# Second-layer FFN input normalisation moved from the Vector engine to the Scalar engine, with its shift computed on GpSimd

A Trainium2 kernel in raw Bass, reviewed for correctness before it was run.

## The reference

~~~python
import numpy as np
import jax
import jax.numpy as jnp
def _softmax(x, axis=-1):
    return jax.nn.softmax(x, axis=axis)
def _gelu(x):
    return jax.nn.gelu(x, approximate=True)
def _silu(x):
    return jax.nn.silu(x)
def _sigmoid(x):
    return jax.nn.sigmoid(x)
def _layernorm(x, axis=-1, eps=1e-05):
    m = jnp.mean(x, axis=axis, keepdims=True)
    v = jnp.var(x, axis=axis, keepdims=True)
    return (x - m) / jnp.sqrt(v + eps)
def _scatter_add(tgt, idx, src, axis=0):
    return tgt.at[idx].add(src)
def _segment_sum(src, seg, n):
    return jax.ops.segment_sum(src, seg, n)
kernel_name = 'mk_xattn_ffn_d2_seqx_r4_c03969'
def setup_inputs(seed: int=0):
    np.random.seed(seed)
    _w = jnp.asarray
    def _rec_inputs():
        import jax
        import jax.numpy as jnp
        _rk = jax.random.key(seed)
        x = -0.0002928 + 1 * jax.random.normal(jax.random.fold_in(_rk, 1), (64, 128, 256), jnp.float32)
        _lenS = 128 - jax.random.randint(jax.random.fold_in(_rk, 7), (64,), 0, max(1, 128 // 4) + 1, jnp.int32)
        _lenS2 = 128 - jax.random.randint(jax.random.fold_in(_rk, 8), (64,), 0, max(1, 128 // 4) + 1, jnp.int32)
        _ctx_1024P = jax.random.normal(jax.random.fold_in(_rk, 11), (64, 16, 256), jnp.float32)
        _ctx_1024c = jax.random.dirichlet(jax.random.fold_in(_rk, 511), 0.3 * jnp.ones((16,), jnp.float32), (64, 128))
        _ctx_1024t = jnp.einsum('bsk,bkd->bsd', _ctx_1024c, _ctx_1024P)
        _ctx_1024t = _ctx_1024t * jax.lax.rsqrt(jnp.mean(jnp.square(_ctx_1024t)) + 1e-12) * 0.953939
        ctx_1024 = -1.39393e-06 + 0.999914 * (_ctx_1024t + 0.3 * jax.random.normal(jax.random.fold_in(_rk, 611), (64, 128, 256), jnp.float32))
        return (x, ctx_1024)
    x, ctx_1024 = _rec_inputs()
    def _L0_xattn_setup():
        import jax, jax.numpy as jnp
        import numpy as np
        import math
        EPS = 1e-08
        LN_EPS = 1e-05
        B, S, E, NH = (2, 512, 256, 4)
        DH = E // NH
        def _mlstm_cell(q, k, v, igate_w, igate_b, fgate_w, fgate_b, out_w):
            Bq, Sq, Eq = q.shape
            if_in = jnp.concatenate([q, k, v], axis=-1)
            ig = jnp.einsum('bsf,hf->bsh', if_in, igate_w) + igate_b
            fg = jnp.einsum('bsf,hf->bsh', if_in, fgate_w) + fgate_b
            ig = jnp.transpose(ig, (0, 2, 1))[..., None]
            fg = jnp.transpose(fg, (0, 2, 1))[..., None]
            qh = q.reshape(Bq, Sq, NH, DH).transpose(0, 2, 1, 3)
            kh = k.reshape(Bq, Sq, NH, DH).transpose(0, 2, 1, 3)
            vh = v.reshape(Bq, Sq, NH, DH).transpose(0, 2, 1, 3)
            log_fg = jax.nn.log_sigmoid(fg)
            cs = jnp.cumsum(log_fg, axis=2)
            cs_shift = jnp.concatenate([jnp.zeros_like(cs[:, :, :1]), cs[:, :, :-1]], axis=2)
            logfg_mat = cs - jnp.swapaxes(cs_shift, -2, -1)
            ltr = jnp.tril(jnp.ones((Sq, Sq), dtype=bool))
            logfg_mat = jnp.where(ltr, logfg_mat, -jnp.inf)
            log_D = logfg_mat + jnp.swapaxes(ig, -2, -1)
            max_log_D = jnp.max(log_D, axis=-1, keepdims=True)
            D = jnp.exp(log_D - max_log_D)
            qk = jnp.einsum('bhsd,bhtd->bhst', qh, kh / math.sqrt(DH))
            C = qk * D
            sum_C_abs = jnp.abs(jnp.sum(C, axis=-1, keepdims=True))
            normaliser = jnp.maximum(sum_C_abs, jnp.exp(-max_log_D))
            C_norm = C / (normaliser + EPS)
            h = jnp.einsum('bhst,bhtd->bhsd', C_norm, vh)
            mean = jnp.mean(h, axis=-1, keepdims=True)
            var = jnp.mean((h - mean) ** 2, axis=-1, keepdims=True)
            h_norm = (h - mean) / jnp.sqrt(var + LN_EPS)
            scale = (1.0 + out_w).reshape(1, NH, 1, DH)
            h_norm = h_norm * scale
            return h_norm.transpose(0, 2, 1, 3).reshape(Bq, Sq, Eq)
        key = jax.random.key(seed)
        ks = jax.random.split(key, 7)
        std_g = math.sqrt(2.0 / (5.0 * 3 * E))
        return {'q': jax.random.normal(ks[0], (B, S, E), dtype=jnp.float32), 'k': jax.random.normal(ks[1], (B, S, E), dtype=jnp.float32), 'v': jax.random.normal(ks[2], (B, S, E), dtype=jnp.float32), 'igate_w': jax.random.normal(ks[3], (NH, 3 * E), dtype=jnp.float32) * std_g, 'igate_b': jax.random.normal(ks[4], (NH,), dtype=jnp.float32) * 0.1, 'fgate_w': jax.random.normal(ks[5], (NH, 3 * E), dtype=jnp.float32) * std_g, 'fgate_b': jnp.linspace(3.4, 6.0, NH, dtype=jnp.float32), 'out_w': jnp.zeros((E,), dtype=jnp.float32)}
    _L0_xattn_all = _L0_xattn_setup()
    _L0_xattn_in = {k: v for k, v in _L0_xattn_all.items() if k in ('igate_w', 'igate_b', 'fgate_w', 'fgate_b', 'out_w')}
    del _L0_xattn_all
    def _L0_ffn_setup():
        import jax, jax.numpy as jnp
        import numpy as np
        EPS = 1e-05
        @jax.custom_vjp
        def ste_quantize(w):
            scale = jnp.maximum(jnp.mean(jnp.abs(w)), EPS)
            return jnp.clip(jnp.round(w / scale), -1.0, 1.0)
        def _ste_fwd(w):
            return (ste_quantize(w), None)
        def _ste_bwd(_, g):
            return (g,)
        ste_quantize.defvjp(_ste_fwd, _ste_bwd)
        key = jax.random.key(seed)
        k1, k2 = jax.random.split(key)
        x = jax.random.normal(k1, (8, 2048, 256), dtype=jnp.float32)
        weight = jax.random.normal(k2, (256, 256), dtype=jnp.float32) * 0.02
        return {'x': x, 'weight': weight}
    _L0_ffn_all = _L0_ffn_setup()
    _L0_ffn_in = {k: v for k, v in _L0_ffn_all.items() if k in ('weight',)}
    del _L0_ffn_all
    def _L1_xattn_setup():
        import jax, jax.numpy as jnp
        import numpy as np
        EMBED_DIM = 256
        B, QL, KL = (4, 512, 512)
        key = jax.random.key(seed)
        k1, k2, k3, k4 = jax.random.split(key, 4)
        hidden_states = jax.random.normal(k1, (B, QL, EMBED_DIM), dtype=jnp.float32)
        decoder_hidden_states = jax.random.normal(k2, (B, KL, EMBED_DIM), dtype=jnp.float32)
        Wq = jax.random.normal(k3, (EMBED_DIM, EMBED_DIM), dtype=jnp.float32) * (1.0 / np.sqrt(EMBED_DIM))
        Wkv = jax.random.normal(k4, (EMBED_DIM, 2 * EMBED_DIM), dtype=jnp.float32) * (1.0 / np.sqrt(EMBED_DIM))
        return {'hidden_states': hidden_states, 'decoder_hidden_states': decoder_hidden_states, 'Wq': Wq, 'Wkv': Wkv}
    _L1_xattn_all = _L1_xattn_setup()
    _L1_xattn_in = {k: v for k, v in _L1_xattn_all.items() if k in ('Wq', 'Wkv')}
    del _L1_xattn_all
    def _L1_ffn_setup():
        import jax, jax.numpy as jnp
        import numpy as np
        HIDDEN = 256
        INNER = 1024
        def _weight_quant(w):
            scale = 1.0 / jnp.clip(jnp.mean(jnp.abs(w)), 1e-05)
            wq = jnp.clip(jnp.round(w * scale), -1.0, 1.0) / scale
            return w + jax.lax.stop_gradient(wq - w)
        def _act_quant(x):
            scale = 127.0 / jnp.clip(jnp.max(jnp.abs(x), axis=-1, keepdims=True), 1e-05)
            xq = jnp.clip(jnp.round(x * scale), -128.0, 127.0) / scale
            return x + jax.lax.stop_gradient(xq - x)
        def _bitlinear(x, w):
            return jnp.einsum('bsi,oi->bso', _act_quant(x), _weight_quant(w))
        key = jax.random.key(seed)
        k0, k1, k2, k3 = jax.random.split(key, 4)
        x = jax.random.normal(k0, (4, 512, HIDDEN), dtype=jnp.float32)
        w_gate = jax.random.normal(k1, (INNER, HIDDEN), dtype=jnp.float32) / np.sqrt(HIDDEN)
        w_up = jax.random.normal(k2, (INNER, HIDDEN), dtype=jnp.float32) / np.sqrt(HIDDEN)
        w_down = jax.random.normal(k3, (HIDDEN, INNER), dtype=jnp.float32) / np.sqrt(INNER)
        return {'x': x, 'w_gate': w_gate, 'w_up': w_up, 'w_down': w_down}
    _L1_ffn_all = _L1_ffn_setup()
    _L1_ffn_in = {k: v for k, v in _L1_ffn_all.items() if k in ('w_gate', 'w_up', 'w_down')}
    del _L1_ffn_all
    return {'x': x, 'ctx_1024': ctx_1024, 'L0_xattn_igate_w': _L0_xattn_in['igate_w'], 'L0_xattn_igate_b': _L0_xattn_in['igate_b'], 'L0_xattn_fgate_w': _L0_xattn_in['fgate_w'], 'L0_xattn_fgate_b': _L0_xattn_in['fgate_b'], 'L0_xattn_out_w': _L0_xattn_in['out_w'], 'L0_ffn_weight': _L0_ffn_in['weight'], 'L1_xattn_Wq': _L1_xattn_in['Wq'], 'L1_xattn_Wkv': _L1_xattn_in['Wkv'], 'L1_ffn_w_gate': _L1_ffn_in['w_gate'], 'L1_ffn_w_up': _L1_ffn_in['w_up'], 'L1_ffn_w_down': _L1_ffn_in['w_down']}
def reference(x, ctx_1024, L0_xattn_igate_w, L0_xattn_igate_b, L0_xattn_fgate_w, L0_xattn_fgate_b, L0_xattn_out_w, L0_ffn_weight, L1_xattn_Wq, L1_xattn_Wkv, L1_ffn_w_gate, L1_ffn_w_up, L1_ffn_w_down):
    import jax
    import jax.numpy as jnp
    def _L0_xattn_ref(q, k, v, igate_w, igate_b, fgate_w, fgate_b, out_w):
        import jax, jax.numpy as jnp
        import numpy as np
        import math
        EPS = 1e-08
        LN_EPS = 1e-05
        B, S, E, NH = (2, 512, 256, 4)
        DH = E // NH
        def _mlstm_cell(q, k, v, igate_w, igate_b, fgate_w, fgate_b, out_w):
            Bq, Sq, Eq = q.shape
            if_in = jnp.concatenate([q, k, v], axis=-1)
            ig = jnp.einsum('bsf,hf->bsh', if_in, igate_w) + igate_b
            fg = jnp.einsum('bsf,hf->bsh', if_in, fgate_w) + fgate_b
            ig = jnp.transpose(ig, (0, 2, 1))[..., None]
            fg = jnp.transpose(fg, (0, 2, 1))[..., None]
            qh = q.reshape(Bq, Sq, NH, DH).transpose(0, 2, 1, 3)
            kh = k.reshape(Bq, Sq, NH, DH).transpose(0, 2, 1, 3)
            vh = v.reshape(Bq, Sq, NH, DH).transpose(0, 2, 1, 3)
            log_fg = jax.nn.log_sigmoid(fg)
            cs = jnp.cumsum(log_fg, axis=2)
            cs_shift = jnp.concatenate([jnp.zeros_like(cs[:, :, :1]), cs[:, :, :-1]], axis=2)
            logfg_mat = cs - jnp.swapaxes(cs_shift, -2, -1)
            ltr = jnp.tril(jnp.ones((Sq, Sq), dtype=bool))
            logfg_mat = jnp.where(ltr, logfg_mat, -jnp.inf)
            log_D = logfg_mat + jnp.swapaxes(ig, -2, -1)
            max_log_D = jnp.max(log_D, axis=-1, keepdims=True)
            D = jnp.exp(log_D - max_log_D)
            qk = jnp.einsum('bhsd,bhtd->bhst', qh, kh / math.sqrt(DH))
            C = qk * D
            sum_C_abs = jnp.abs(jnp.sum(C, axis=-1, keepdims=True))
            normaliser = jnp.maximum(sum_C_abs, jnp.exp(-max_log_D))
            C_norm = C / (normaliser + EPS)
            h = jnp.einsum('bhst,bhtd->bhsd', C_norm, vh)
            mean = jnp.mean(h, axis=-1, keepdims=True)
            var = jnp.mean((h - mean) ** 2, axis=-1, keepdims=True)
            h_norm = (h - mean) / jnp.sqrt(var + LN_EPS)
            scale = (1.0 + out_w).reshape(1, NH, 1, DH)
            h_norm = h_norm * scale
            return h_norm.transpose(0, 2, 1, 3).reshape(Bq, Sq, Eq)
        return _mlstm_cell(q, k, v, igate_w, igate_b, fgate_w, fgate_b, out_w)
    def _L0_ffn_ref(x, weight):
        import jax, jax.numpy as jnp
        import numpy as np
        EPS = 1e-05
        @jax.custom_vjp
        def ste_quantize(w):
            scale = jnp.maximum(jnp.mean(jnp.abs(w)), EPS)
            return jnp.clip(jnp.round(w / scale), -1.0, 1.0)
        def _ste_fwd(w):
            return (ste_quantize(w), None)
        def _ste_bwd(_, g):
            return (g,)
        ste_quantize.defvjp(_ste_fwd, _ste_bwd)
        w_ternary = ste_quantize(weight)
        scale = jnp.maximum(jnp.mean(jnp.abs(weight)), EPS)
        return jnp.einsum('bsi,oi->bso', x, w_ternary * scale)
    def _L1_xattn_ref(hidden_states, decoder_hidden_states, Wq, Wkv):
        import jax, jax.numpy as jnp
        import numpy as np
        EMBED_DIM = 256
        B, QL, KL = (4, 512, 512)
        d = Wq.shape[0]
        scale = 1.0 / np.sqrt(d)
        query = hidden_states @ Wq
        kv = decoder_hidden_states @ Wkv
        key, value = jnp.split(kv, 2, axis=-1)
        scores = jnp.einsum('bqd,bkd->bqk', query, key) * scale
        w = jax.nn.softmax(scores, axis=-1)
        return jnp.einsum('bqk,bkd->bqd', w, value)
    def _L1_ffn_ref(x, w_gate, w_up, w_down):
        import jax, jax.numpy as jnp
        import numpy as np
        HIDDEN = 256
        INNER = 1024
        def _weight_quant(w):
            scale = 1.0 / jnp.clip(jnp.mean(jnp.abs(w)), 1e-05)
            wq = jnp.clip(jnp.round(w * scale), -1.0, 1.0) / scale
            return w + jax.lax.stop_gradient(wq - w)
        def _act_quant(x):
            scale = 127.0 / jnp.clip(jnp.max(jnp.abs(x), axis=-1, keepdims=True), 1e-05)
            xq = jnp.clip(jnp.round(x * scale), -128.0, 127.0) / scale
            return x + jax.lax.stop_gradient(xq - x)
        def _bitlinear(x, w):
            return jnp.einsum('bsi,oi->bso', _act_quant(x), _weight_quant(w))
        gate = jax.nn.silu(_bitlinear(x, w_gate))
        up = _bitlinear(x, w_up)
        return _bitlinear(gate * up, w_down)
    x = x + _L0_xattn_ref(_layernorm(x, axis=-1), ctx_1024, ctx_1024, L0_xattn_igate_w, L0_xattn_igate_b, L0_xattn_fgate_w, L0_xattn_fgate_b, L0_xattn_out_w)
    x = x + _L0_ffn_ref(_layernorm(x, axis=-1), L0_ffn_weight)
    x = x + _L1_xattn_ref(_layernorm(x, axis=-1), ctx_1024, L1_xattn_Wq, L1_xattn_Wkv)
    x = x + _L1_ffn_ref(_layernorm(x, axis=-1), L1_ffn_w_gate, L1_ffn_w_up, L1_ffn_w_down)
    return x
_drawn_inputs = setup_inputs
def setup_inputs(seed=0):
    import zlib
    import numpy as np
    out = dict(_drawn_inputs(seed))
    spreads = {'L0_xattn_out_w': (0.0, 0.1)}
    factors = {'L0_xattn_igate_b': 64.0}
    for name, (base, spread) in spreads.items():
        noise = np.random.default_rng([zlib.crc32(name.encode()), seed]).standard_normal(out[name].shape)
        drawn = base * np.exp(spread * noise) if base else spread * noise
        out[name] = jnp.asarray(drawn.astype(out[name].dtype))
    for name, factor in factors.items():
        out[name] = (out[name] * factor).astype(out[name].dtype)
    return out
~~~

## The kernel before

This version passed the check below.

Parts that the change does not touch are left out, as marked.

~~~python
from contextlib import ExitStack
import concourse.bass as bass
from concourse import mybir
P = 128
B = 64
E = 256
NH = 4
DH = E // NH
EC = E // P
GB = 4
NG = B // GB
INNER = 1024
IC = INNER // P
AUG = DH + 1
VG = E + 2 * NH + NH
BANKS = 8
SUM_BANK = (5, 0, 1, 5)
LN_EPS = 1e-5
NORM_EPS = 1e-8
Q_EPS = 1e-5
ROUND = 12582912.0
ALU = mybir.AluOpType
ACT = mybir.ActivationFunctionType
AX = mybir.AxisListType
# ... lines 25 to 27 left out
STAGES = ("GA", "T1", "F0", "DX", "MB", "QK", "T2", "SC", "UA", "WT", "UB", "O", "TQ", "VG", "TT")
NEW, MID, OLD = {"TQ", "TT", "VG"}, {"GA", "DX", "MB", "QK", "UA", "UB"}, {"T1", "F0", "T2", "SC", "WT", "O"}
USES = {"UA": 2, "UB": 2, "TT": 2, "GA": 1, "MB": 1}
def uses(groups):
    return [(s, i) for s in STAGES if any(s in g for g in groups) for i in range(USES.get(s, GB))]
FIRST, SECOND, BODY, NEXT, LAST = (uses(g) for g in ((NEW,), (NEW, MID), (NEW, MID, OLD), (MID, OLD), (OLD,)))
ROUNDS = len(BODY) // BANKS
# ... lines 35 to 47 left out
def build(nc, x, ctx_in, ig_w, ig_b, fg_w, fg_b, out_w, w0, wq, wkv, w_gate, w_up, w_down, out):
    rows_q = nc.dram_tensor("rows_q", [B, P, E], BF16, kind="Internal").ap()
    with ExitStack() as ctx:
        def sb(name, shape, dt=F32):
            return ctx.enter_context(nc.sbuf_tensor(name, shape, dt))
        def sem(name):
            return ctx.enter_context(nc.semaphore(name))
        ps = [ctx.enter_context(nc.psum_tensor(f"bank{k}", [P, 512], F32)) for k in range(BANKS)]
# ... lines 56 to 64 left out
        magic = sb("magic", [P, 1])
        zero = sb("zero", [P, 4])
        WX = sb("WX", [P, EC, VG])
        WGQ = sb("WGQ", [P, EC, 2 * NH])
        gate_bias = sb("gate_bias", [P, 2 * NH])
        GT = sb("GT", [P, EC, E])
        W0T = sb("W0T", [P, EC, E])
        WGU = sb("WGU", [P, EC, 2, INNER], BF16)
        WD = sb("WD", [P, IC, E], BF16)
# ... lines 74 to 104 left out
        hi_b = sb("hi_b", [96, 2, P], BF16)
        mid_b = sb("mid_b", [96, 2, P], BF16)
        mT = sb("mT", [16, P])
        D = sb("D", [P, GB, NH, P])
        C = sb("C", [P, GB, NH, P])
        us = sb("us", [P, GB, NH, AUG])
        usq = sb("usq", [P, GB, NH, DH])
        hvar = sb("hvar", [P, 16])
        hsum = sb("hsum", [P, 16])
        hn = sb("hn", [P, 16])
        he = sb("he", [P, 16])
        hv = sb("hv", [P, 16])
        hr = sb("hr", [P, 16])
        hh = sb("hh", [P, GB, E])
        x1 = sb("x1", [P, GB, E])
        x2 = sb("x2", [P, GB, E])
        x3 = sb("x3", [P, GB, E])
        nrm = sb("nrm", [P, GB, E])
        x1T = sb("x1T", [P, GB, E])
        x2T = sb("x2T", [P, GB, E])
        shift = sb("shift", [P, GB])
        negmax = sb("negmax", [P, GB])
        esum = sb("esum", [P, GB])
        einv = sb("einv", [P, GB])
        ew = sb("ew", [P, GB, P])
        ewT = sb("ewT", [P, GB, P])
        st = [sb(f"st{i}", [P, GB, 6]) for i in range(4)]
        mv = [sb(f"mv{i}", [P, GB, 2]) for i in range(4)]
        ve = [sb(f"ve{i}", [P, GB]) for i in range(4)]
        rs = [sb(f"rs{i}", [P, GB]) for i in range(4)]
        def flat(t):
            names = " ".join("abc"[:len(t.shape) - 1])
            return t[tuple(slice(None) for _ in t.shape)].rearrange(f"p {names} -> p ({names})")
        def rows(t, n, dt=F32):
            return flat(t).bitcast(dt).rearrange("p (r n) -> p r n", n=n) if dt != F32 else \
                flat(t).rearrange("p (r n) -> p r n", n=n)
        w_qk, w_qkT = x1T, hh
        w_raw = [x2T[:, 0:2, :], raw[:, :, :], rows(D, E), rows(C, E)]
        halves = rows(wtmp, E, BF16)
        w_tern = [wtern[:, 0:2, :], halves[:, 0:8, :], halves[:, 8:16, :], wtern[:, :, :]]
        full = [sem(f"full{k}") for k in range(BANKS)]
        clear = [sem(f"clear{k}") for k in range(BANKS)]
        wload = [sem(f"wload{i}") for i in range(8)]
        consts = sem("consts")
        sel0 = sem("sel0")
        wprep = sem("wprep")
        wpe = sem("wpe")
        sums = sem("sums")
        turned = sem("turned")
        wcopy = sem("wcopy")
        tern = sem("tern")
        ready = sem("ready")
        x_in = [sem(f"x_in{p}") for p in range(2)]
        c_in = [sem(f"c_in{p}") for p in range(2)]
        x_out = sem("x_out")
        stats = [sem(f"stats{i}") for i in range(4)]
        aggr = [sem(f"aggr{i}") for i in range(4)]
        veps = [sem(f"veps{i}") for i in range(4)]
        rstd = [sem(f"rstd{i}") for i in range(4)]
        qn_ready = sem("qn_ready")
        shift_ready = sem("shift_ready")
        mean_rstd = sem("mean_rstd")
        nrm_ready = [sem(f"nrm_ready{i}") for i in range(2)]
        d_exp = sem("d_exp")
        d_cut = sem("d_cut")
        u_copied = sem("u_copied")
        hstep = sem("hstep")
        h_var = sem("h_var")
        h_rstd = sem("h_rstd")
        h_out = sem("h_out")
        h_scaled = sem("h_scaled")
        hchain = sem("hchain")
        x1_ready = sem("x1_ready")
        x2_ready = sem("x2_ready")
        x3_ready = sem("x3_ready")
        vaug_ready = sem("vaug_ready")
        gstep = sem("gstep")
        g_exp = sem("g_exp")
        g_log = sem("g_log")
        key_ready = sem("key_ready")
        g_ready = sem("g_ready")
        am_copied = sem("am_copied")
# ... lines 187 to 194 left out
        FB = 4
        fx = [xg[:, 0, :, :], xg[:, 1, :, :], cg[:, 0, :, :], cg[:, 1, :, :]]
        fn = raw[:, 0:GB, :]
        fr = raw[:, GB:2 * GB, :]
        famax = sb("famax", [P, FB])
# ... lines 200 to 214 left out
        hback = sb("hback", [P, FB])
        fo = [x3, x1]
        f_in = [sem(f"f_in{p}") for p in range(4)]
        f_out = [sem(f"f_out{p}") for p in range(2)]
        f_n = sem("f_n")
        f_am = sem("f_am")
        f_sc = sem("f_sc")
        f_r = sem("f_r")
        f_q = sem("f_q")
        q_out = sem("q_out")
# ... lines 225 to 265 left out
        def _(sp):
# ... lines 267 to 280 left out
            def store(g):
                sp.wait_ge(x3_ready, GB * g + GB)
                sp.dma_start(grp(out, g), x3[:, :, :]).then_inc(x_out, 16)
            def load(g, p):
                sp.wait_ge(vaug_ready, GB * (g - 1))
# ... lines 286 to 318 left out
            def turn(g, p, first, last):
                if not first and not (isinstance(g, int) and g + 3 >= NG):
                    q = (p + 3) % 4
                    sp.dma_start(fq[:, q, :, :], grp(rows_q, g + 3)).then_inc(f_in[q], 16)
# ... lines 323 to 329 left out
        def _(pe):
# ... lines 331 to 372 left out
            def turn(bank, n, m, z, y, w, p):
# ... lines 374 to 383 left out
                for stage in STAGES:
# ... lines 385 to 409 left out
                    if stage == "TQ":
                        for b in range(GB):
                            o = open_("TQ", b)
                            pe.wait_ge(qn_ready, GB * n + b + 1)
                            if b == 0:
                                pe.wait_ge(c_in[p], 8 * (n - p) + 16)
# ... lines 416 to 466 left out
                    if stage in ("T1", "T2"):
                        for b in range(GB):
# ... lines 469 to 472 left out
                            shut(mm, stage, b)
                    if stage == "F0":
                        for b in range(GB):
                            o = open_("F0", b)
                            moved("T1", b)
                            for c in range(EC):
                                mm = pe.matmul(o[:, 0:E], x1T[:, b, c * P:(c + 1) * P], W0T[:, c, :],
                                               start=(c == 0), stop=(c == EC - 1))
                            shut(mm, "F0", b)
                    if stage == "SC":
                        for b in range(GB):
# ... lines 484 to 540 left out
            def ffn_turn(g, p, first, last):
                for s in range(FB):
# ... lines 543 to 546 left out
                    elif not last:
                        quant_t(i + 1, 0, g + 1, (p + 1) % 4)
                    if s > 1 or not first:
                        product_rows(i - 2, s + 2)
                    if s > 2 or not first:
                        down(i - 3, s + 1)
            feed_forward(pe, ffn_turn)
# ... lines 554 to 559 left out
        def _(act):
            act.preload_act_table_set("natural_log_exp_and_others")
            act.wait_ge(wpe, 1)
            for c in range(EC):
                act.activation(WGQ[:, c, :], ps[0][:, 8 * c:8 * c + 8], ACT.Copy, scale=8.0)
                a = act.activation(WX[:, c, E:E + 8], ps[0][:, 16 + 8 * c:24 + 8 * c], ACT.Copy)
            a.then_inc(wcopy, 1)
            act.wait_ge(wpe, 2)
            act.activation(gate_bias[:, :], ps[1][:, 0:8], ACT.Copy)
            act.activation(head_scale[:, :], ps[1][:, 128:128 + E], ACT.Copy, bias=1.0).then_inc(wcopy, 1)
            for w in range(2):
                act.wait_ge(wpe, 3 + w)
# ... lines 572 to 574 left out
            act.activation(GT[:, :, :], ps[4][:, :].rearrange("p (c n) -> p c n", c=2), ACT.Copy,
                           scale=1.0 / 16.0).then_inc(wcopy, 1)
            pb = [ps[6][:, :].bitcast(BF16), ps[7][:, :].bitcast(BF16)]
            done = 0
            for n, cols in enumerate((2, 2, 2, 8)):
                for c in range(cols):
                    done += 1
                    act.wait_ge(turned, done)
                    dst = (W0T[:, c, :] if n == 0 else WGU[:, c, n - 1, :] if n < 3 else WD[:, c, :])
                    act.activation(dst, pb[c % 2][:, 0:(E if n in (0, 3) else INNER)], ACT.Copy).then_inc(wcopy, 1)
            act.wait_ge(wcopy, 19)
            act.sem_inc(ready, 1)
            def turn(bank, n, m, z, y, w, p):
                q = 1 - p
                def filled(stage, i=0):
                    k, value = bank(stage, i)
                    act.wait_ge(full[k], value)
                    return ps[k], clear[k]
                def scale_row(b):
                    if b == 0:
                        act.wait_ge(f_sc, 3 * y + 3)
                        act.wait_ge(f_q, y + 1)
                    act.activation(fr[:, b, :], fn[:, b, :], ACT.Identity, scale=fs127[:, b:b + 1],
                                   bias=magic[:, 0:1]).then_inc(f_r, 1)
                def store_rows():
                    act.wait_ge(f_q, w + 2)
                    act.dma_start(grp(rows_q, w), fq[:, 3, :, :]).then_inc(q_out, 16)
                for stage in STAGES:
                    if (stage, 0) not in bank.at:
                        continue
                    if stage == "T2" and w is not None:
                        store_rows()
                    if stage == "GA":
                        o, done = filled("GA")
                        act.activation(ncs[:, :], o[0:96, P:2 * P], ACT.Copy)
                        act.activation(am[:, 0, :], o[0:96, 0:P], ACT.Copy).then_inc(done, 1)
                    if stage in ("T1", "T2"):
                        for b in range(GB):
                            o, done = filled(stage, b)
                            act.activation((x1T if stage == "T1" else x2T)[:, b, :], o[:, 0:E], ACT.Copy).then_inc(done, 1)
                    if stage == "MB":
                        o, done = filled("MB")
                        act.activation(thr[q][:, :], o[:, 0:16], ACT.Exp).then_inc(done, 1)
                    if stage == "DX":
                        for b in range(GB):
                            o, done = filled("DX", b)
                            act.activation(D[:, b, :, :], o[:, :].rearrange("p (h s) -> p h s", h=NH),
                                           ACT.Exp).then_inc(done, 1)
                    if stage == "SC":
                        for b in range(GB):
                            o, done = filled("SC", b)
                            act.wait_ge(maxed, GB * z + b + 1)
                            act.activation(ew[:, b, :], o[:, 0:P], ACT.Exp, bias=negmax[:, b:b + 1],
                                           accum_out=esum[:, b:b + 1]).then_inc(done, 1)
                    if stage == "TQ":
                        act.wait_ge(shift_ready, n + 1)
                        for b in range(GB):
                            act.activation(qn[:, b, :], xg[:, p, b, :], ACT.Identity, scale=rs[0][:, b:b + 1],
                                           bias=shift[:, b:b + 1]).then_inc(qn_ready, 1)
                        for b in range(GB):
                            o, done = filled("TQ", b)
                            act.activation(qcT[p][:, :, b, :], o[:, :].rearrange("p (c s) -> p c s", c=4),
                                           ACT.Copy).then_inc(done, 1)
                    if stage in ("UA", "UB"):
                        for b in range(GB):
                            if half(b)[0] != stage:
                                continue
                            o, done = filled(*half(b))
                            v = o[:, 0:NH * AUG].rearrange("p (h d) -> p h d", h=NH)
                            act.activation(us[:, b, :, :], v, ACT.Copy)
                            act.activation(usq[:, b, :, :], v[:, :, 0:DH], ACT.Square).then_inc(done, 1)
                    if stage == "WT":
                        for b in range(GB):
                            o, done = filled("WT", b)
                            act.activation(ewT[:, b, :], o[:, 0:P], ACT.Copy).then_inc(done, 1)
                    if stage == "TT":
                        for r in range(EC):
                            o, done = filled("TT", r)
                            act.activation(keyT[p][:, r, :], o[:, :], ACT.Copy).then_inc(done, 1)
                        k, value = bank("TT", EC - 1)
                        act.wait_ge(clear[k], value + 1)
                        act.sem_inc(key_ready, 1)
                    if stage == "VG":
                        for b in range(GB):
                            o, done = filled("VG", b)
                            act.activation(vg[p][:, b, :], o[:, 0:VG], ACT.Copy).then_inc(done, 1)
                            if y is not None:
                                scale_row(b)
                        act.wait_ge(gstep, 4 * n + 3)
                        act.activation(gexp[:, :, :], gabs[:, :, :], ACT.Exp, scale=-1.0).then_inc(g_exp, 1)
                        act.wait_ge(g_exp, n + 1)
                        act.activation(glog[:, :, :], gexp[:, :, :], ACT.Ln, bias=1.0).then_inc(g_log, 1)
                if w is not None and z is None:
                    store_rows()
                if y is not None and n is None:
                    for b in range(GB):
                        scale_row(b)
            schedule(act, turn)
            act.sem_inc(phase1, 1)
            act.wait_ge(phase1, 2)
            def filled2(k, i):
                act.wait_ge(ffull[k], i + 1)
            def quantised_t(i, s):
                filled2(0, i)
                act.activation(fqT[:, s % 2, :, :], ps[0][:, :].bitcast(BF16)[:, 0:E].rearrange("p (c t) -> p c t", c=EC),
                               ACT.Copy).then_inc(fclear[0], 1)
            def silu(i, s, g, p):
                if s == 0:
                    act.wait_ge(f_back, g + 1)
                for half in range(2):
                    k = 1 + 2 * half
                    filled2(k, i)
                    act.activation(fsil[:, s % 2, half, :], ps[k][:, :], ACT.Silu,
                                   scale=fback[:, p, s % FB, 0:1]).then_inc(fclear[k], 1)
            def scale_product(i, s):
                act.wait_ge(f_hs, i + 1)
                act.activation(fhr[:, s % 2, :], fh[:, s % 2, :], ACT.Identity, scale=hscale[:, s % FB:s % FB + 1],
                               bias=magic[:, 0:1]).then_inc(f_hr, 1)
            def product_t(i, s):
                for half in range(2):
# ... lines 695 to 699 left out
            def ffn_turn(g, p, first, last):
                for s in range(FB):
                    i = FB * g + s
                    silu(i, s, g, p % 2)
                    if s or not first:
                        scale_product(i - 1, s + 3)
                    if s < FB - 1 or not last:
                        quantised_t(i + 1, s + 1)
                    if s > 1 or not first:
                        product_t(i - 2, s + 2)
            feed_forward(act, ffn_turn)
# ... lines 711 to 714 left out
        def _(pool):
# ... lines 716 to 721 left out
            pool.memset(magic[:, :], ROUND)
            pool.memset(zero[:, :], 0.0)
            pool.memset(ones[:, :], 1.0)
            pool.memset(pick[:, :, :], 0.0)
# ... lines 726 to 742 left out
            pool.wait_ge(sel0, 3)
            n = 3
            for m in (ident, ident_h):
                pool.affine_select(out=m[:, :], in_=m[:, :], compare_op=ALU.not_equal, fill=1.0,
                                   base=0, pattern=[[-1, P]], channel_multiplier=1)
            pool.affine_select(out=upto[:, :], in_=upto[:, :], compare_op=ALU.is_ge, fill=0.0,
                               base=0, pattern=[[1, P]], channel_multiplier=-1)
            pool.affine_select(out=before[:, :], in_=before[:, :], compare_op=ALU.is_gt, fill=0.0,
                               base=0, pattern=[[1, P]], channel_multiplier=-1).then_inc(consts, 1)
            for m, v in ((pick, 1.0), (unpick, -1.0)):
                for k in range(3):
                    pool.affine_select(out=m[:, :, :], in_=m[:, :, :], compare_op=ALU.not_equal, fill=v,
                                       base=-32 * k, pattern=[[-1, 16], [0, P]],
                                       channel_multiplier=1).then_inc(sel0, 1)
                    n += 1
                    pool.wait_ge(sel0, n)
            pool.sem_inc(ready, 1)
            def power(i, group):
                pool.wait_ge(veps[i], group + 1)
                pool.tensor_tensor(rs[i][:, :], ve[i][:, :], minus_half[:, 0:GB], ALU.pow).then_inc(rstd[i], 1)
            def cut(bank, m):
                for b in range(GB):
                    k, value = bank("DX", b)
                    hold("pool", pool, clear[k], value + 1)
                    pool.affine_select(out=D[:, b, :, :], in_=D[:, b, :, :], compare_op=ALU.is_ge, fill=0.0,
                                       base=0, pattern=[[0, NH], [1, P]], channel_multiplier=-1).then_inc(d_cut, 1)
            def turn(bank, n, m, z, y, w, p):
                if m is not None:
                    cut(bank, m)
                if z is not None:
                    power(2, z)
                def scale_heads(b):
                    k, value = bank(*half(b))
                    pool.wait_ge(clear[k], value + 1)
                    pool.tensor_tensor(hh[:, b, :].rearrange("p (h d) -> p h d", h=NH), us[:, b, :, 0:DH],
                                       head_scale[:, :].rearrange("p (h d) -> p h d", h=NH),
                                       ALU.mult).then_inc(h_scaled, 1)
                if m is not None:
                    scale_heads(0)
                    scale_heads(1)
                if n is not None:
                    power(0, n)
                    pool.wait_ge(rstd[0], n + 1)
                    pool.tensor_tensor(shift[:, :], mv[0][:, :, 0], rs[0][:, :], ALU.mult).then_inc(mean_rstd, 1)
                    pool.wait_ge(mean_rstd, n + 1)
                    pool.tensor_tensor(shift[:, :], zero[:, 0:GB], shift[:, :], ALU.subtract).then_inc(shift_ready, 1)
                if m is not None:
                    scale_heads(2)
                    scale_heads(3)
                    pool.wait_ge(h_var, m + 1)
                    pool.tensor_tensor(hr[:, :], hv[:, :], minus_half[:, :], ALU.pow).then_inc(h_rstd, 1)
                if z is not None:
                    power(3, z)
                if m is not None:
                    power(1, m)
                if n is not None:
                    for b in range(GB):
                        k, value = bank("VG", b)
                        pool.wait_ge(clear[k], value + 1)
                        mean = vg[p][:, b, E + 2 * NH:VG].unsqueeze(2).broadcast_to([P, NH, DH])
                        pool.tensor_tensor(vaug[p][:, b, :, 0:DH], cg[:, p, b, :].rearrange("p (h d) -> p h d", h=NH),
                                           mean, ALU.subtract).then_inc(vaug_ready, 1)
                if y is not None:
                    pool.wait_ge(f_r, GB * y + GB)
                    pool.wait_ge(q_out, 16 * y + 16)
                    pool.tensor_tensor(fq[:, 3, :, :], fr[:, :, :],
                                       magic[:, 0:1].unsqueeze(1).broadcast_to([P, GB, E]),
                                       ALU.subtract).then_inc(f_q, 1)
            schedule(pool, turn)
            def ffn_round(i, s):
                pool.wait_ge(f_hr, i + 1)
                pool.tensor_tensor(fhq[:, s % 2, :], fhr[:, s % 2, :], magic[:, 0:1].broadcast_to([P, INNER]),
                                   ALU.subtract).then_inc(f_hq, 1)
            def ffn_turn(g, p, first, last):
                for s in range(FB):
                    if s or not first:
                        ffn_round(FB * g + s - 1, s + 3)
            feed_forward(pool, ffn_turn)
            ffn_round(B - 1, 3)
        @block.vector
        def _(dve):
# ... lines 824 to 835 left out
            for n, count in enumerate((E * E, INNER * E, INNER * E, INNER * E)):
# ... lines 837 to 839 left out
                link(dve.tensor_scalar(mean_abs[:, n:n + 1], ps[SUM_BANK[n]][:, 0:1], 1.0 / count, Q_EPS,
                                       ALU.mult, ALU.max))
                link(dve.reciprocal(mean_inv[:, n:n + 1], mean_abs[:, n:n + 1]))
                link(dve.tensor_scalar(w_raw[n], w_raw[n], mean_inv[:, n:n + 1], ROUND, ALU.mult, ALU.add))
                link(dve.tensor_scalar(w_raw[n], w_raw[n], ROUND, 1.0, ALU.subtract, ALU.min))
                if n == 3:
                    dve.wait_ge(turned, 2)
                dve.tensor_scalar(w_tern[n], w_raw[n], -1.0, None, ALU.max).then_inc(tern, 1)
            link(dve.tensor_scalar(down_scale[:, :], mean_abs[:, 3:4], 1.0 / 127.0, None, ALU.mult))
            for k in range(BANKS):
                dve.sem_inc(clear[k], 1)
# ... lines 851 to 855 left out
            dve.sem_inc(ready, 1)
            def statistics(i, src, group):
                for b in range(GB):
                    dve.bn_stats(st[i][:, b, :], src[:, b, :]).then_inc(stats[i], 1)
                hold("dve", dve, stats[i], GB * group + GB)
                for b in range(GB):
                    dve.bn_aggr(mv[i][:, b, :], st[i][:, b, :]).then_inc(aggr[i], 1)
                dve.wait_ge(aggr[i], GB * group + GB)
                dve.tensor_scalar(ve[i][:, :], mv[i][:, :, 1], LN_EPS, 64.0 if i == 0 else 1.0,
                                  ALU.add, ALU.mult).then_inc(veps[i], 1)
            def normalise(i, dst, src, group, done):
                dve.wait_ge(rstd[i], group + 1)
                for b in range(GB):
                    dve.tensor_scalar(dst[:, b, :], src[:, b, :], mv[i][:, b, 0:1], rs[i][:, b:b + 1],
                                      ALU.subtract, ALU.mult).then_inc(done, 1)
            def turn(bank, n, m, z, y, w, p):
                q = 1 - p
# ... lines 873 to 879 left out
                def cut_product(pair):
                    dve.wait_ge(d_cut, GB * m + 2 * pair + 2)
                    for odd in range(2):
                        o, done = filled("QK", 2 * pair + odd)
                        view = [t[:, 2 * pair:2 * pair + 2, odd::2, :] for t in (C, D)]
                        dve.tensor_tensor(view[0], o[:, :].rearrange("p (b h s) -> p b h s", b=2, h=2),
                                          view[1], ALU.mult).then_inc(done, 1)
                if m is not None:
                    moved("GA", 0)
                    dve.tensor_tensor_scan(out=am[:, 1, :], data0=am[:, 0, :], data1=am[:, 0, :], initial=-3.0e38,
                                           op0=ALU.max, op1=ALU.max).then_inc(am_ready, 1)
                    dve.wait_ge(am_ready, m + 1)
                    dve.tensor_copy(hi_b[:, :, :], am[:, :, :]).then_inc(sstep, 1)
                    dve.wait_ge(sstep, 3 * m + 1)
                    dve.scalar_tensor_tensor(out=r1[:, :, :], in0=hi_b[:, :, :], scalar=below[0:96, 0:1],
                                             in1=am[:, :, :], op0=ALU.mult, op1=ALU.add).then_inc(sstep, 1)
                    dve.wait_ge(sstep, 3 * m + 2)
                    dve.tensor_copy(mid_b[:, :, :], r1[:, :, :]).then_inc(sstep, 1)
                    dve.wait_ge(sstep, 3 * m + 3)
                    dve.scalar_tensor_tensor(out=spl[q][:, :, :], in0=mid_b[:, :, :], scalar=below[0:96, 1:2],
                                             in1=r1[:, :, :], op0=ALU.mult, op1=ALU.add).then_inc(spl_ready, 1)
                    dve.tensor_tensor(mT[:, :], ncs[0:16, :], am[0:16, 1, :], ALU.subtract).then_inc(m_ready, 1)
                if y is not None:
                    if not isinstance(y, int) or y > 0:
                        dve.wait_ge(f_r, GB * y)
                    normalise(3, fn, x3, y, f_n)
                if z is not None:
                    for b in range(GB):
                        o, done = filled("F0", b)
                        dve.scalar_tensor_tensor(out=x2[:, b, :], in0=o[:, 0:E], scalar=mean_abs[:, 0:1],
                                                 in1=x1[:, b, :], op0=ALU.mult, op1=ALU.add).then_inc(done, 1)
                    moved("F0", GB - 1)
                    statistics(2, x2, z)
                if y is not None:
                    dve.wait_ge(f_n, GB * y + GB)
                    dve.tensor_reduce(famax[:, :], fn[:, :, :], AX.X, ALU.max,
                                      apply_absolute_value=True).then_inc(f_am, 1)
                if z is not None:
                    normalise(2, nrm, x2, z, nrm_ready[1])
                if y is not None:
                    dve.wait_ge(f_am, y + 1)
                    dve.tensor_scalar(fscale[:, :], famax[:, :], Q_EPS, None, ALU.max).then_inc(f_sc, 1)
                if m is not None:
                    cut_product(0)
                if y is not None:
                    dve.wait_ge(f_sc, 3 * y + 1)
                    dve.reciprocal(fainv[:, :], fscale[:, :]).then_inc(f_sc, 1)
                    for k in range(2):
                        dve.tensor_scalar(back[:, bass.ds(y * GB, GB), k], fscale[:, :], mean_abs[:, 1 + k:2 + k],
                                          1.0 / 127.0, ALU.mult, ALU.mult).then_inc(fsc1, 1)
                    dve.wait_ge(f_sc, 3 * y + 2)
                    dve.tensor_scalar(fs127[:, :], fainv[:, :], 127.0, None, ALU.mult).then_inc(f_sc, 1)
                if m is not None:
                    cut_product(1)
                if z is not None:
                    for b in range(GB):
                        k, value = bank("SC", b)
# ... lines 937 to 940 left out
                    dve.reciprocal(einv[:, :], esum[:, :]).then_inc(inved, 1)
                if n is not None:
                    dve.wait_ge(x_in[p], 8 * (n - p) + 16)
                    statistics(0, xg[:, p, :, :], n)
                if m is not None:
                    for b in range(GB):
                        moved(*half(b))
                        dve.tensor_reduce(hvar[:, 4 * b:4 * b + 4], usq[:, b, :, :], AX.X, ALU.add).then_inc(u_copied, 1)
                    sums = us[:, :, :, DH:AUG].rearrange("p b h o -> p (b h o)")
                    dve.scalar_tensor_tensor(out=hn[:, :], in0=sums, scalar=-1.0, in1=sums,
                                             op0=ALU.mult, op1=ALU.max).then_inc(hchain, 1)
                    dve.wait_ge(hchain, 5 * m + 1)
                    dve.tensor_tensor(he[:, :], hn[:, :], thr[q][:, :], ALU.max).then_inc(hchain, 1)
# ... lines 954 to 956 left out
                    dve.scalar_tensor_tensor(out=he[:, :], in0=hn[:, :], scalar=LN_EPS * DH, in1=hn[:, :],
                                             op0=ALU.mult, op1=ALU.mult).then_inc(hchain, 1)
                    dve.wait_ge(hchain, 5 * m + 4)
                    dve.wait_ge(u_copied, GB * m + GB)
                    dve.tensor_tensor(hsum[:, :], hvar[:, :], he[:, :], ALU.add).then_inc(hchain, 1)
                    dve.wait_ge(hchain, 5 * m + 5)
                    dve.tensor_scalar(hv[:, :], hsum[:, :], 1.0 / DH, None, ALU.mult).then_inc(h_var, 1)
                if z is not None:
                    dve.wait_ge(inved, z + 1)
                    if not isinstance(z, int) or z > 0:
                        dve.wait_ge(x_out, 16 * z)
                    for b in range(GB):
                        o, done = filled("O", b)
                        dve.scalar_tensor_tensor(out=x3[:, b, :], in0=o[:, 0:E], scalar=einv[:, b:b + 1],
                                                 in1=x2[:, b, :], op0=ALU.mult, op1=ALU.add).then_inc(done, 1)
                    moved("O", GB - 1)
                    dve.sem_inc(x3_ready, GB)
                    statistics(3, x3, z)
                if m is not None:
                    dve.wait_ge(h_rstd, m + 1)
                    dve.wait_ge(h_scaled, GB * m + GB)
                    heads = hh[:, :, :].rearrange("p b (h d) -> p (b h) d", h=NH)
                    dve.tensor_tensor(heads, heads, hr[:, :].unsqueeze(2).broadcast_to([P, GB * NH, DH]),
                                      ALU.mult).then_inc(h_out, 1)
                    dve.wait_ge(h_out, m + 1)
                    dve.tensor_tensor(x1[:, :, :], xg[:, q, :, :], hh[:, :, :], ALU.add).then_inc(x1_ready, 1)
                    dve.wait_ge(x1_ready, m + 1)
                    statistics(1, x1, m)
                rep = [P, 3, GB, NH]
                if n is not None:
                    moved("VG", GB - 1)
                    dve.tensor_tensor(gates[:, :, :], vg[p][:, :, E:E + 2 * NH],
                                      gate_bias[:, :].unsqueeze(1).broadcast_to([P, GB, 2 * NH]),
                                      ALU.add).then_inc(gstep, 1)
                    dve.wait_ge(gstep, 4 * n + 1)
                    dve.tensor_scalar(gneg[:, :, :], gates[:, :, NH:], -1.0, None, ALU.mult).then_inc(gstep, 1)
                    dve.wait_ge(gstep, 4 * n + 2)
                    dve.tensor_tensor(gabs[:, :, :], gates[:, :, NH:], gneg[:, :, :], ALU.max).then_inc(gstep, 1)
                    dve.tensor_copy(igr[:, :, 0:16].rearrange("p k (b h) -> p k b h", b=GB),
                                    gates[:, :, 0:NH].unsqueeze(1).broadcast_to(rep)).then_inc(g_ready, 1)
                    dve.tensor_scalar(gneg[:, :, :], gneg[:, :, :], 0.0, None, ALU.max).then_inc(gstep, 1)
                if n is not None:
                    dve.wait_ge(gstep, 4 * n + 4)
                    dve.wait_ge(g_log, n + 1)
                    dve.tensor_tensor(nlf[:, :, 0:16].rearrange("p k (b h) -> p k b h", b=GB),
                                      gneg[:, :, :].unsqueeze(1).broadcast_to(rep),
                                      glog[:, :, :].unsqueeze(1).broadcast_to(rep), ALU.add).then_inc(g_ready, 1)
                if m is not None:
                    normalise(1, nrm, x1, m, nrm_ready[0])
            schedule(dve, turn)
            dve.wait_ge(fsc1, 2 * NG)
# ... lines 1008 to 1010 left out
            def ffn_mul(i, s, g, p):
                if s == 0:
                    dve.wait_ge(f_back, g + 1)
                for half in range(2):
# ... lines 1015 to 1017 left out
                    ins = dve.scalar_tensor_tensor(out=fh[:, s % 2, half * 512:(half + 1) * 512], in0=ps[k][:, :],
                                             scalar=fback[:, p, s % FB, 1:2], in1=fsil[:, s % 2, half, :],
                                             op0=ALU.mult, op1=ALU.mult)
                    ins.then_inc(fclear[k], 1)
                dve.wait_ge(fclear[4], i + 2)
# ... lines 1023 to 1028 left out
            def row_inverse(i, s):
                dve.wait_ge(fsc2, 3 * i + 1)
                dve.reciprocal(hinv[:, s % FB:s % FB + 1], hback[:, s % FB:s % FB + 1]).then_inc(fsc2, 1)
                dve.tensor_scalar(hmax[:, s % FB:s % FB + 1], hback[:, s % FB:s % FB + 1], down_scale[:, 0:1], None,
                                  ALU.mult).then_inc(fsc2, 1)
                dve.wait_ge(fsc2, 3 * i + 2)
                dve.tensor_scalar(hscale[:, s % FB:s % FB + 1], hinv[:, s % FB:s % FB + 1], 127.0, None,
                                  ALU.mult).then_inc(f_hs, 1)
            def ffn_out(i, s, g, p):
                if s == 0:
# ... lines 1039 to 1042 left out
                dve.scalar_tensor_tensor(out=fo[p % 2][:, s, :], in0=ps[7][:, 0:E],
                                         scalar=hmax[:, s % FB:s % FB + 1], in1=fx[p][:, s % FB, :],
                                         op0=ALU.mult, op1=ALU.add).then_inc(fclear[7], 1)
            scales(0, 0)
            def ffn_turn(g, p, first, last):
                for s in range(FB):
# ... lines 1049 to 1055 left out
                    row_inverse(i, s)
                    if s == 1 and not last:
                        scales(g + 1, 1 - p % 2)
            dve.wait_ge(x_out, 16 * NG)
# ... lines 1060 to 1063 left out
_INS = ['x', 'ctx_1024', 'L0_xattn_igate_w', 'L0_xattn_igate_b', 'L0_xattn_fgate_w', 'L0_xattn_fgate_b',
        'L0_xattn_out_w', 'L0_ffn_weight', 'L1_xattn_Wq', 'L1_xattn_Wkv', 'L1_ffn_w_gate', 'L1_ffn_w_up',
        'L1_ffn_w_down']
_OUTS = [((64, 128, 256), 'float32')]
def kernel(**inputs):
# ... lines 1069 to 1074 left out
    for name in _INS:
        a = _np.ascontiguousarray(inputs[name])
        arrays[f"in_{name}_dram"] = a
        args.append(nc.dram_tensor(f"in_{name}_dram", a.shape, _mybir.dt.from_np(a.dtype), kind="ExternalInput").ap())
    for i, (shape, dtype) in enumerate(_OUTS):
        dt = _mybir.dt.from_np(_np.dtype(dtype))
        args.append(nc.dram_tensor(f"out_{i}_dram", shape, dt, kind="ExternalOutput").ap())
# ... lines 1082 to 1085 left out
~~~

## The change

The Vector engine carries much of a turn, so the change takes the layer-1 FFN layernorm application off it. The Scalar engine now forms `fn` as `x3 * rstd + shift`, one `Identity` activation per row block with per-partition scale and bias. GpSimd supplies `shift = -mean * rstd` through a helper `shifts`, shared with the query normalisation, with separate `shift`, `mean_rstd` and `shift_ready` for the two uses. The activations run at the F0 stage, or at the end of a drain turn that has no F0.

~~~diff
--- before.py
+++ after.py
@@ -121,9 +121,9 @@
         x3 = sb("x3", [P, GB, E])
         nrm = sb("nrm", [P, GB, E])
         x1T = sb("x1T", [P, GB, E])
         x2T = sb("x2T", [P, GB, E])
-        shift = sb("shift", [P, GB])
+        shift = [sb(f"shift{i}", [P, GB]) for i in range(2)]
         negmax = sb("negmax", [P, GB])
         esum = sb("esum", [P, GB])
         einv = sb("einv", [P, GB])
         ew = sb("ew", [P, GB, P])
@@ -161,10 +161,10 @@
         aggr = [sem(f"aggr{i}") for i in range(4)]
         veps = [sem(f"veps{i}") for i in range(4)]
         rstd = [sem(f"rstd{i}") for i in range(4)]
         qn_ready = sem("qn_ready")
-        shift_ready = sem("shift_ready")
-        mean_rstd = sem("mean_rstd")
+        shift_ready = [sem(f"shift_ready{i}") for i in range(2)]
+        mean_rstd = [sem(f"mean_rstd{i}") for i in range(2)]
         nrm_ready = [sem(f"nrm_ready{i}") for i in range(2)]
         d_exp = sem("d_exp")
         d_cut = sem("d_cut")
         u_copied = sem("u_copied")
@@ -595,14 +595,21 @@
                         act.wait_ge(f_sc, 3 * y + 3)
                         act.wait_ge(f_q, y + 1)
                     act.activation(fr[:, b, :], fn[:, b, :], ACT.Identity, scale=fs127[:, b:b + 1],
                                    bias=magic[:, 0:1]).then_inc(f_r, 1)
+                def normalise_rows():
+                    act.wait_ge(shift_ready[1], y + 1)
+                    for b in range(GB):
+                        act.activation(fn[:, b, :], x3[:, b, :], ACT.Identity, scale=rs[3][:, b:b + 1],
+                                       bias=shift[1][:, b:b + 1]).then_inc(f_n, 1)
                 def store_rows():
                     act.wait_ge(f_q, w + 2)
                     act.dma_start(grp(rows_q, w), fq[:, 3, :, :]).then_inc(q_out, 16)
                 for stage in STAGES:
                     if (stage, 0) not in bank.at:
                         continue
+                    if stage == "F0" and y is not None:
+                        normalise_rows()
                     if stage == "T2" and w is not None:
                         store_rows()
                     if stage == "GA":
                         o, done = filled("GA")
@@ -626,12 +633,12 @@
                             act.wait_ge(maxed, GB * z + b + 1)
                             act.activation(ew[:, b, :], o[:, 0:P], ACT.Exp, bias=negmax[:, b:b + 1],
                                            accum_out=esum[:, b:b + 1]).then_inc(done, 1)
                     if stage == "TQ":
-                        act.wait_ge(shift_ready, n + 1)
+                        act.wait_ge(shift_ready[0], n + 1)
                         for b in range(GB):
                             act.activation(qn[:, b, :], xg[:, p, b, :], ACT.Identity, scale=rs[0][:, b:b + 1],
-                                           bias=shift[:, b:b + 1]).then_inc(qn_ready, 1)
+                                           bias=shift[0][:, b:b + 1]).then_inc(qn_ready, 1)
                         for b in range(GB):
                             o, done = filled("TQ", b)
                             act.activation(qcT[p][:, :, b, :], o[:, :].rearrange("p (c s) -> p c s", c=4),
                                            ACT.Copy).then_inc(done, 1)
@@ -664,8 +671,9 @@
                         act.activation(gexp[:, :, :], gabs[:, :, :], ACT.Exp, scale=-1.0).then_inc(g_exp, 1)
                         act.wait_ge(g_exp, n + 1)
                         act.activation(glog[:, :, :], gexp[:, :, :], ACT.Ln, bias=1.0).then_inc(g_log, 1)
                 if w is not None and z is None:
+                    normalise_rows()
                     store_rows()
                 if y is not None and n is None:
                     for b in range(GB):
                         scale_row(b)
@@ -759,8 +767,14 @@
             pool.sem_inc(ready, 1)
             def power(i, group):
                 pool.wait_ge(veps[i], group + 1)
                 pool.tensor_tensor(rs[i][:, :], ve[i][:, :], minus_half[:, 0:GB], ALU.pow).then_inc(rstd[i], 1)
+            def shifts(k, i, group):
+                pool.wait_ge(rstd[i], group + 1)
+                pool.tensor_tensor(shift[k][:, :], mv[i][:, :, 0], rs[i][:, :], ALU.mult).then_inc(mean_rstd[k], 1)
+                pool.wait_ge(mean_rstd[k], group + 1)
+                pool.tensor_tensor(shift[k][:, :], zero[:, 0:GB], shift[k][:, :],
+                                   ALU.subtract).then_inc(shift_ready[k], 1)
             def cut(bank, m):
                 for b in range(GB):
                     k, value = bank("DX", b)
                     hold("pool", pool, clear[k], value + 1)
@@ -781,19 +795,17 @@
                     scale_heads(0)
                     scale_heads(1)
                 if n is not None:
                     power(0, n)
-                    pool.wait_ge(rstd[0], n + 1)
-                    pool.tensor_tensor(shift[:, :], mv[0][:, :, 0], rs[0][:, :], ALU.mult).then_inc(mean_rstd, 1)
-                    pool.wait_ge(mean_rstd, n + 1)
-                    pool.tensor_tensor(shift[:, :], zero[:, 0:GB], shift[:, :], ALU.subtract).then_inc(shift_ready, 1)
+                    shifts(0, 0, n)
                 if m is not None:
                     scale_heads(2)
                     scale_heads(3)
                     pool.wait_ge(h_var, m + 1)
                     pool.tensor_tensor(hr[:, :], hv[:, :], minus_half[:, :], ALU.pow).then_inc(h_rstd, 1)
                 if z is not None:
                     power(3, z)
+                    shifts(1, 3, z)
                 if m is not None:
                     power(1, m)
                 if n is not None:
                     for b in range(GB):
@@ -898,12 +910,8 @@
                     dve.wait_ge(sstep, 3 * m + 3)
                     dve.scalar_tensor_tensor(out=spl[q][:, :, :], in0=mid_b[:, :, :], scalar=below[0:96, 1:2],
                                              in1=r1[:, :, :], op0=ALU.mult, op1=ALU.add).then_inc(spl_ready, 1)
                     dve.tensor_tensor(mT[:, :], ncs[0:16, :], am[0:16, 1, :], ALU.subtract).then_inc(m_ready, 1)
-                if y is not None:
-                    if not isinstance(y, int) or y > 0:
-                        dve.wait_ge(f_r, GB * y)
-                    normalise(3, fn, x3, y, f_n)
                 if z is not None:
                     for b in range(GB):
                         o, done = filled("F0", b)
                         dve.scalar_tensor_tensor(out=x2[:, b, :], in0=o[:, 0:E], scalar=mean_abs[:, 0:1],
~~~

## The check

The check is the build for the chip, then a run in the instruction-level simulator with its race detector on. The run must end, and the outputs must be finite and agree with the reference within bounds. The ways it can end:

A. it passes
B. a data race: two accesses to the same memory (SBUF, PSUM or DRAM) that nothing orders, a PSUM bank conflict among them
C. a semaphore race: a wait that different increments can meet, or an increment or clear that is not ordered with a wait and can change what the wait sees
D. deadlock or hang: instructions wait on each other for ever, whether the build finds the cycle, the simulator stops, or the run times out
E. NaN or inf turns up in an output or on the way
F. wrong values: finite, but they differ from the reference by more than the check allows
G. a read of memory that was never written or still holds another tile's data, or an access out of bounds
H. the build refuses the kernel: no space, an operand or instruction that the hardware rules do not allow, or a check of the builder such as low-precision accumulation
I. the chip stops the program with an error

## The review, before the run

**Drain turns (least trusted).** `normalise_rows` starts with `act.wait_ge(shift_ready[1], y + 1)`. It has two call sites. The F0 one is guarded by `y is not None`. The other sits under `if w is not None and z is None:`, which tests `w` but not `y`.

The lags follow from the waits. `scale_row` wants `f_q >= y + 1`, `store_rows` wants `f_q >= w + 2`, and Pool wants `q_out >= 16 * y + 16`. These fit w = y - 1 with initial credits on `f_q` and `q_out`.

With NG = 16:
- Turn 16 has m=15, z=14, y=13, w=12.
- Turn 17 has z=15, y=14, w=13.
- Turn 18 has y=15, w=14, z None.
- Group 15 still has to reach `rows_q`, because the FFN loads `grp(rows_q, g + 3)` up to 15.

That store cannot be in turn 18. `store_rows()` precedes `scale_row` there, and it would wait on a rounding that needs those rows. The visible ACT code after `schedule(act, turn)` has no store. The natural place is turn 19 with w=15 and y None. There the unguarded branch evaluates `None + 1`, and construction stops with a TypeError. `schedule` is not shown, so an SP store of the last group remains possible. Then turn 18 would be the only entry and the branch would be correct.

**x3.** ACT's read follows DVE's write. The chain is `moved("O", GB - 1)`, `statistics(3)`, `veps[3]`, `power(3, z)`, `rstd[3]`, `shift_ready[1]`. DVE overwrites `x3` in the same turn only after `filled("O", b)`. O needs ewT, which ACT copies at WT, after F0 in ACT's order. Safe.

**fn.** DVE's reduce waits `f_n >= GB * y + GB`, and ACT now makes 4 increments per group. ACT's `scale_row` waits `f_sc >= 3 * y + 3`, which follows that reduce. The next write of `fn` comes after those reads. ACT's own read then write is same-engine order, as with `gneg` on DVE in the passing version. Safe.

**fs127.** The deleted `dve.wait_ge(f_r, GB * y)` also kept DVE from overwriting `fs127` under the previous `scale_row`. The new `f_n` increments come later in ACT's order than those activations, and DVE waits for them first. Safe.

**mv[3], ve[3], rs[3], shift[1].** DVE no longer waits `rstd[3]` itself. Its `f_n` wait implies `shift_ready[1]`, hence Pool's reads of `ve[3]` and `mv[3]`, before the next `statistics(3)`. Pool rewrites `rs[3]` and `shift[1]` only after the new `veps[3]`, which follows ACT's reads. Safe.

**Counts.** `shift_ready[1]` and `mean_rstd[1]` rise once per z, from 0 to 15, and waits are group + 1. `shift_ready[0]` keeps its n + 1 protocol. Each has one incrementing engine, so no semaphore race is visible.

**Deadlock.** ACT at F0 of turn t waits on Pool work of turn t - 1, z = t - 3. That needs O and the statistics of turn t - 1, and nothing from ACT's turn t. DVE's `f_n` wait comes before DVE work that feeds T2, while ACT normalises before T2. No cycle.

**Numerics and initialisation.** `rs[3]` uses factor 1.0; only i = 0 carries 64. So `x3 * rs + shift` is the right layernorm. The different rounding can flip a few quantisation steps, but the previous arithmetic was not bit-exact either. `shift[1]` is first written for z=0 and first read by ACT for y=0 one turn later.

**Legality and space.** Scale and bias as [P, 1] pointers match the `qn` activation. The change adds 16 bytes per partition and two semaphores. Pool touches only SBUF. No PSUM use changes.

The steady state closes; the last drain turn does not close from the code shown.

A 0.34, B 0.04, C 0.01, D 0.04, E 0.01, F 0.02, G 0.01, H 0.52, I 0.01

Forecast: H.

## The result

The version failed with a data race.

~~~text
RaceCondition: Single-core race (core 0)
WRITE(raw) without proper synchronization with prior op READ(raw) which is Activation instruction #881, but this WRITE is only synchronized with Activation instructions through #880.
Prior Instruction I-3828 : ACT Activation wait:S[f_q]>=14 out=[dt.float32@raw_set+1024:[[2048, 128], [1, 256]]] in=[dt.float32@raw_set:[[2048, 128], [1, 256]], dt.float32@magic_set:[[1, 128], [1, 1]], dt.float32@fs127_set:[[4, 128], [1, 1]], 0] func=ActivationFunctionType.Identity  update:S[f_r]++1
Current Instruction I-3841 : ACT Activation wait:S[shift_ready1]>=15 out=[dt.float32@raw_set:[[2048, 128], [1, 256]]] in=[dt.float32@x3_set:[[1024, 128], [1, 256]], dt.float32@shift1_set:[[4, 128], [1, 1]], dt.float32@rs3_set:[[4, 128], [1, 1]], 0] func=ActivationFunctionType.Identity  update:S[f_n]++1
~~~

## The repair

A later version passed the same check. Against the failing version:

~~~diff
--- before.py
+++ after.py
@@ -592,18 +592,20 @@
                     return ps[k], clear[k]
                 def scale_row(b):
                     if b == 0:
                         act.wait_ge(f_sc, 3 * y + 3)
                         act.wait_ge(f_q, y + 1)
                     act.activation(fr[:, b, :], fn[:, b, :], ACT.Identity, scale=fs127[:, b:b + 1],
                                    bias=magic[:, 0:1]).then_inc(f_r, 1)
                 def normalise_rows():
                     act.wait_ge(shift_ready[1], y + 1)
+                    if not isinstance(y, int) or y > 0:
+                        act.wait_ge(f_r, GB * y)
                     for b in range(GB):
                         act.activation(fn[:, b, :], x3[:, b, :], ACT.Identity, scale=rs[3][:, b:b + 1],
                                        bias=shift[1][:, b:b + 1]).then_inc(f_n, 1)
                 def store_rows():
                     act.wait_ge(f_q, w + 2)
                     act.dma_start(grp(rows_q, w), fq[:, 3, :, :]).then_inc(q_out, 16)
                 for stage in STAGES:
                     if (stage, 0) not in bank.at:
                         continue
~~~

## Why

**Fault.** `fn` now has its writer and its second reader on one engine, and the wait between them was dropped. Before the change DVE wrote `fn`, after `dve.wait_ge(f_r, GB * y)`. That wait held the write until `scale_row` had read the previous group. The change deleted the wait along with the DVE code. In `normalise_rows` ACT waits only on `shift_ready[1]`.

**Reading the message.** `fn` is rows 0 to 3 of `raw` and `fr` is rows 4 to 7, so element 1024 = 4 * 256 is `fr` row 0.
- The prior instruction reads `raw` at 0, writes 1024 and waits `f_q` >= 14. That is `scale_row(0)` with y + 1 = 14, so y = 13.
- The current instruction writes `raw` at 0 and waits `shift_ready1` >= 15. That is row 0 of `normalise_rows` with y = 14.

This is a write after a read on ACT, one group apart.

**Why only there.** `schedule` is left out; the lags m = n - 1, z = n - 2, y = n - 3 are inferred, with turns numbered from 0.

In turns 3 to 15 `scale_row` sits in the VG stage. ACT then issues the exponent and executes `act.wait_ge(g_exp, n + 1)`. That wait is on ACT's own later instruction, so it covers the four `scale_row` calls before it.

In turn 16 n is None. The calls move to the end of the turn, after the last UB activation, and no self-wait follows. Turn 17 reaches F0 with y = 14.

The `shift_ready[1]` value it waits for was raised by Pool in turn 16. In Pool's order `scale_heads(3)`, which waits for `clear` of the UB bank, comes first. Then come `power(3, z)` and `shifts(1, 3, z)`. Only later does Pool reach `pool.wait_ge(f_r, GB * y + GB)`.

So the semaphore carries ACT's progress up to the UB activation and not the `scale_row` after it. That matches "through #880" with the read at #881, though the instruction numbers themselves are not shown line by line. `store_rows` does wait on `f_q`, which would carry `f_r`, but it runs at T2, after F0.

By the same count the call under `if w is not None and z is None:` had the same gap for y = 15, since `normalise_rows()` precedes `store_rows()`. No run shows that second report.

**Repair.** `act.wait_ge(f_r, GB * y)` inside `normalise_rows` is the cure. In the code shown only `scale_row` increments `f_r`, four times per group and on completion. For y = 14 the wait is for 56 = 4 * 14, all reads of groups 0 to 13. It covers both call sites. It cannot deadlock, because those calls precede it in ACT's own order. It is a real ordering, not a silenced check.

The guard `if not isinstance(y, int) or y > 0` only skips an empty wait for group 0. The rest of the change (the two `shift` tiles, their semaphores, the Pool helper `shifts`) needed no alteration.

**Not settled.** On DVE, `gabs` reads `gneg`, and the in-place `max` overwrites `gneg` without a wait on that read. The checker accepted it in the passing version. Nothing shown says why that write after read is allowed and this one is not.

## On a chip

Harm on a chip is not shown and looks unlikely: by the inferred turns seven activations (three of `scale_row`, four of T1) lie between the read and the write, and the Trainium skill's "TensorE: Matmul & The Clock Gate" calls ScalarE's queue strict FIFO. "ScalarE: Activation LUTs" says that back-to-back ACTIVATEs overlap by about 93 ns, so program order alone is not stated as a completion guarantee. No chip run is shown.

## The review in hindsight

The review named the right buffer and closed it with the wrong rule: "The next write of `fn` comes after those reads. ACT's own read then write is same-engine order, as with `gneg` on DVE in the passing version. Safe."

It took issue order on ACT for an ordering that the checker accepts, on the strength of one precedent from another engine. The printed code gave grounds for doubt. ACT waits on its own increments at `act.wait_ge(g_exp, n + 1)`, there for a read after a write, and at `act.wait_ge(clear[k], value + 1)` before `key_ready`. The deleted `dve.wait_ge(f_r, GB * y)` guarded exactly this read.

The review weighed that deleted wait only for `fs127`. Asking which ACT instructions `shift_ready[1]` carries, turn by turn, would have shown the VG self-wait in full turns and none after the `scale_row` calls in drain turns.

The forecast H rested on a turn with w set and y None. The run got past the build, and the repaired version passes with that branch unchanged, so no turn reaches that branch with y None. The schedule that would have settled this is left out, so the doubt was fair. The 0.04 for a data race followed from the wrong step above.

## What to carry to other kernels

When work moves to another engine, list every wait deleted with it and name each access it ordered. If the writer now sits on the reader's engine, do not count issue order as an ordering; look for a wait that covers the read's completion, or an explicit drain.
Repeat the check for prologue and drain turns. A self-wait from an unrelated stage can cover the steady state and be absent when that stage is skipped.
